# A change to a kernel

A Trainium2 kernel in raw Bass. Each change is traced through the code before it is run; then its result is given, and at the end why.

## The inputs

From the reference program:

~~~python
kernel_name = 'mk_decoder_preln_d1_seqx_r4_10c95d'
~~~

The reference program's inputs, by name, type and shape:

~~~text
x: float32 [16, 128, 512]
ctx_2048: float32 [16, 128, 512]
L0_attn_wq: float32 [2048, 512]
L0_attn_wk: float32 [2048, 512]
L0_attn_wv: float32 [2048, 512]
L0_attn_wo: float32 [512, 2048]
L0_attn_q_norm_w: float32 [128]
L0_attn_k_norm_w: float32 [128]
L0_attn_rope_cos: float32 [512, 64]
L0_attn_rope_sin: float32 [512, 64]
L0_xattn_w: float32 [512]
L0_xattn_u: float32 [512]
L0_ffn_gate_w: float32 [16, 512]
L0_ffn_w1: float32 [16, 704, 512]
L0_ffn_w2: float32 [16, 512, 352]
L0_ffn_shared_w1: float32 [1408, 512]
L0_ffn_shared_w2: float32 [512, 704]
~~~

## The kernel

This version passes the check below. Parts that the changes do not touch are left out, as marked.

~~~python
from contextlib import ExitStack
import concourse.bass as bass
from concourse import mybir
F32 = mybir.dt.float32
F32R = mybir.dt.float32r
ACT = mybir.ActivationFunctionType
ALU = mybir.AluOpType
AX = mybir.AxisListType
P = 128
B, T, D = 16, 128, 512
NH, DH = 16, 128
E, TOPK, I = 16, 6, 352
NE = E + 2
KC = D // P
HG = 2
NG = NH // HG
IP = 384
IC = IP // P
NQ = B // 2
WCOLS = KC * 2 * I + IC * D
PIECE = WCOLS // B
QK_COLS, V_COLS = KC * 512, KC * 256
W2_AT = KC * 2 * I
NSTEP_B, NSTEP_F = NG * B, NE * B
LN_EPS, RMS_EPS = 1e-5, 1e-6
SCALE, CAP = DH ** -0.5, 50.0
NEG = -1e38
TERMS = ((0, 0), (0, 1), (1, 0))
def wait(eng, sem, count):
    if not isinstance(count, int) or count > 0:
        eng.wait_ge(sem, count)
def build(nc, x, ctxT, weights, qw, kw, cos, sin, wkv_w, wkv_u, gateT, out):
    xT_att = nc.dram_tensor("xT_att", (B, P, 2 * D), F32, kind="Internal").ap()
    xT_ffn = nc.dram_tensor("xT_ffn", (B, P, 2 * D), F32, kind="Internal").ap()
    with ExitStack() as ctx:
        def sb(name, shape, dt=F32):
            return ctx.enter_context(nc.sbuf_tensor(name, shape, dt))
        def sem(name):
            return ctx.enter_context(nc.semaphore(name))
# ... lines 40 to 42 left out
        xT = sb("xT", [P, 2, 2, D], F32R)
# ... lines 44 to 51 left out
        stage = sb("stage", [P, 2, 2, D], F32R)
# ... lines 53 to 67 left out
        kS, oS, a2, e2, e2v, pS, qS, wrst = (seg(n) for n in ("kS", "oS", "a2", "e2", "e2v", "pS", "qS", "wrst"))
        dE, aA, vS = (sb(n, [P, KC * 2, T]) for n in ("dE", "aA", "vS"))
        wcol = sb("wcol", [P, KC])
        ucol = sb("ucol", [P, KC])
        gate = sb("gate", [P, KC, E])
        gate_hl = sb("gate_hl", [P, 2, KC, E], F32R)
        lg, pr, gt, eq, rank, run = (sb(n, [P, B, E]) for n in ("lg", "pr", "gt", "eq", "rank", "run"))
        m8 = sb("m8", [P, B, 8])
        mx, sm, rsm, cnt = (sb(n, [P, B]) for n in ("mx", "sm", "rsm", "cnt"))
        def flat(t):
            return t[:, :, :].rearrange("p a b -> p (a b)")
        sq, rot = flat(a2)[:, 0:512], flat(e2)[:, 0:512]
        th, ex, on = flat(e2v)[:, 0:256], flat(pS)[:, 0:256], flat(qS)[:, 0:256]
# ... lines 81 to 83 left out
        bank = [ctx.enter_context(nc.psum_tensor(f"bank{i}", [P, 512], F32)) for i in range(8)]
# ... lines 85 to 90 left out
        def wait_apart(dve, sem_, count):
            wait(dve, sem_, count)
            if not isinstance(count, int):
                sites.append(sem_)
                dve.tensor_copy(hold[:, len(sites):len(sites) + 1], hold[:, 0:1])
        def ln_stats(dve, k, b, slot, used=0):
            for j in range(2):
                dve.bn_stats(st6[:, slot, j, :], xres[:, b + j, :]).then_inc(stats_done, 1)
            for j in range(2):
                wait_apart(dve, stats_done, 2 * k + j + 1)
                dve.bn_aggr(mv[:, slot, j, :], st6[:, slot, j, :]).then_inc(aggr_done, 1)
            dve.wait_ge(aggr_done, 2 * k + 2)
            wait(dve, ln_done, used)
            dve.tensor_scalar(nmean[:, slot, :], mv[:, slot, :, 0], -1.0, None, ALU.mult).then_inc(mean_done, 1)
            dve.tensor_scalar(rstd[:, slot, :], mv[:, slot, :, 1], LN_EPS, None, ALU.add).then_inc(var_done, 1)
        def ln_pool(pool, k, slot):
            pool.wait_ge(var_done, k + 1)
            pool.tensor_tensor(rstd[:, slot, :], rstd[:, slot, :], expo[:, 0:2], ALU.pow).then_inc(rstd_done, 1)
            pool.wait_ge(mean_done, k + 1)
            pool.wait_ge(rstd_done, k + 1)
            pool.tensor_tensor(nmean[:, slot, :], nmean[:, slot, :], rstd[:, slot, :], ALU.mult).then_inc(nm_done, 1)
        def ln_norm(act, k, b, slot):
            act.wait_ge(nm_done, k + 1)
            for j in range(2):
                act.activation(xn[:, slot, j, :], xres[:, b + j, :], ACT.Identity, bias=nmean[:, slot, j:j + 1],
                               scale=rstd[:, slot, j:j + 1]).then_inc(ln_done, 1)
        def transposes(pe, out, src, done):
            for c in range(KC):
                last = pe.transpose(out[:, c * P:(c + 1) * P], src(c), ident[:, :])
            last.then_inc(done, 1)
        def piece_act(act, even, par, gpar, at):
            act.wait_ge(piece_in[par], 8 * even + 16)
            act.activation(w_hl[0][:, gpar, at], raw[:, par, :], ACT.Copy).then_inc(piece_hi, 1)
        def piece_pool(pool, number, par, gpar, at):
            pool.wait_ge(piece_hi, number + 1)
            pool.tensor_tensor(w_hl[1][:, gpar, at], raw[:, par, :], w_hl[0][:, gpar, at].bitcast(F32),
                               ALU.subtract).then_inc(piece_lo, 1)
        def looped(eng, body, n):
            body(0)
            with eng.Fori(1, n) as q:
                body(q)
        ld_x0, ld_x1, ld_x, ld_c, ld_t, consts = sem("ld_x0"), sem("ld_x1"), sem("ld_x"), sem("ld_c"), sem("ld_t"), sem("consts")
        trA, hiA, loA, stA, tabs = sem("trA"), sem("hiA"), sem("loA"), sem("stA"), sem("tabs")
        def normed_pairs(eng, step):
            step(-1, True, False)
            step(0, True, True)
            with eng.Fori(1, NQ - 1) as q:
                step(q, True, True)
            step(NQ - 1, False, True)
        with nc.Block() as block:
            @block.sync
            def _(sp):
                xt = x.rearrange("b t d -> t b d")
                for at, done in ((slice(0, 2), ld_x0), (slice(2, 4), ld_x1), (slice(4, B), ld_x)):
                    sp.dma_start(xres[:, at, :], xt[:, at, :]).then_inc(done, 16)
                for par in range(2):
                    sp.dma_start(raw[:, par, :], weights[par]).then_inc(piece_in[par], 16)
                for dst, src in ((cos_in, cos), (sin_in, sin), (qw_in, qw), (kw_in, kw)):
                    sp.dma_start(dst, src.partition_broadcast(P)).then_inc(ld_t, 16)
                for dst, src in ((wcol[:, :], wkv_w), (ucol[:, :], wkv_u), (flat(gate), gateT)):
                    sp.dma_start(dst, src).then_inc(ld_c, 16)
                def store(q):
                    for j in range(2):
                        sp.wait_ge(hiA, 2 * q + j + 1)
                        sp.wait_ge(loA, 2 * q + j + 1)
                        sp.dma_start(xT_att[2 * q + j],
                                     stage[:, j, :, :].rearrange("p h n -> p (h n)").bitcast(F32)).then_inc(stA, 16)
                with sp.Fori(0, NQ - 1) as q:
                    store(q)
                    for par in range(2):
                        sp.wait_ge(piece_lo, 2 * q + par + 1)
                        sp.dma_start(raw[:, par, :], weights[2 * q + 2 + par]).then_inc(piece_in[par], 16)
                store(NQ - 1)
                sp.wait_ge(stA, 16 * B)
            @block.scalar
            def _(act):
                def step(q, front, mid):
                    if mid:
                        for j in range(2):
                            act.wait_ge(trA, 2 * q + j + 1)
                            if j == 0:
                                wait(act, stA, 32 * q)
                            act.activation(stage[:, j, 0, :], bank[j][:, :], ACT.Copy).then_inc(hiA, 1)
                    if front:
                        ln_norm(act, q + 1, 2 * q + 2, 0)
                    if mid:
                        for par in range(2):
                            piece_act(act, 2 * q, par, 0, bass.ds((2 * q + par) * PIECE, PIECE))
                normed_pairs(act, step)
            @block.gpsimd
            def _(pool):
                pool.memset(expo[:, :], -0.5).then_inc(consts, 1)
                pool.memset(ident[:, :], 0.0).then_inc(consts, 1)
                pool.wait_ge(consts, 2)
                pool.affine_select(out=ident[:, :], in_=ident[:, :], compare_op=ALU.not_equal, fill=1.0, base=0,
                                   pattern=[[-1, P]], channel_multiplier=1).then_inc(ident_done, 1)
                pool.memset(mask[:, :, :], 1.0).then_inc(consts, 1)
                pool.memset(kscale[:, :], SCALE / CAP).then_inc(consts, 1)
                pool.memset(hold[:, :], 0.0).then_inc(consts, 1)
                pool.wait_ge(consts, 5)
                pool.affine_select(out=mask[:, :, :], in_=mask[:, :, :], compare_op=ALU.is_ge, fill=0.0, base=0,
                                   pattern=[[0, HG], [1, T]], channel_multiplier=-1).then_inc(consts, 1)
                pool.memset(comb[:, E:NE, :], 0.5).then_inc(consts, 1)
                for par in range(2):
                    pool.memset(vE[:, par, 0, :, 128:129].bitcast(F32), 1.0).then_inc(consts, 1)
                    pool.memset(vE[:, par, 0, :, 129:130].bitcast(F32), 0.0).then_inc(consts, 1)
                    pool.memset(vE[:, par, 1, :, 128:130].bitcast(F32), 0.0).then_inc(consts, 1)
                def step(q, front, mid):
                    if front:
                        ln_pool(pool, q + 1, 0)
                    if mid:
                        for par in range(2):
                            piece_pool(pool, 2 * q + par, par, 0, bass.ds((2 * q + par) * PIECE, PIECE))
                normed_pairs(pool, step)
            @block.vector
            def _(dve):
                dve.wait_ge(consts, 5)
                def step(q, front, mid):
                    if front:
                        if isinstance(q, int):
                            dve.wait_ge((ld_x0, ld_x1)[q + 1], 16)
                        else:
                            dve.wait_ge(ld_x, 16)
                        ln_stats(dve, q + 1, 2 * q + 2, 0, used=2 * q + 2)
                    if mid:
                        for j in range(2):
                            dve.wait_ge(hiA, 2 * q + j + 1)
                            dve.tensor_tensor(stage[:, j, 1, :], bank[j][:, :], stage[:, j, 0, :].bitcast(F32),
                                              ALU.subtract).then_inc(loA, 1)
                normed_pairs(dve, step)
            @block.tensor
            def _(pe):
                pe.wait_ge(ident_done, 1)
                def step(q, front, mid):
                    if front:
                        for j in range(2):
                            pe.wait_ge(ln_done, 2 * q + j + 3)
                            if mid:
                                pe.wait_ge(hiA, 2 * q + j + 1)
                                pe.wait_ge(loA, 2 * q + j + 1)
                            transposes(pe, bank[j], lambda c: xn[:, 0, j, c * P:(c + 1) * P], trA)
                normed_pairs(pe, step)
        xT_in = [sem("xT_in0"), sem("xT_in1")]
        (qk_done, s_done, ot_done, v_done, wo_done, pv_done, t_done, sq_done, th_done, ex_done, oT_hi, p_hi,
         v_hi, qkT_hi, k_out, ss_done, oT_lo, p_lo, v_lo, acc_done, rden_done, on_done, qkT_lo,
         mask_done, ms_done, pw_done, rms_done, rot_done) = (sem(n) for n in (
             "qk_done", "s_done", "ot_done", "v_done", "wo_done", "pv_done", "t_done", "sq_done", "th_done",
             "ex_done", "oT_hi", "p_hi", "v_hi", "qkT_hi", "k_out", "ss_done", "oT_lo", "p_lo", "v_lo",
             "acc_done", "rden_done", "on_done", "qkT_lo", "mask_done", "ms_done", "pw_done",
             "rms_done", "rot_done"))
        S_, OT_, V_, Y_, O_, QT_ = bank[2:8]
        heads = lambda ap: ap.rearrange("p (h n) -> p h n", h=HG)
        def attention(eng, step):
            for i in range(4):
                step(i, i % 2, i, 0, 0, 0, True, i > 0, i > 1, i > 2)
            def group(base, gp, last):
                with eng.Fori(4, B - 1, 2) as b:
                    s = eng.snap(base + b)
                    step(s, 0, b, base, gp, gp, True, True, True, True)
                    step(s + 1, 1, b + 1, base, gp, gp, True, True, True, True)
                for i in range(3 if last else 4):
                    step(base + B + i, i % 2, i, base + B, 1 - gp, gp if i < 3 else 1 - gp,
                         not last, not last or i < 1, not last or i < 2, True)
            with eng.Fori(0, NSTEP_B - 4 * B + 1, 2 * B) as base:
                group(base, 0, False)
                group(base + B, 1, False)
            group(NSTEP_B - 2 * B, 0, False)
            group(NSTEP_B - B, 1, True)
        with nc.Block() as block:
            @block.sync
            def _(sp):
                def step(s, par, b, first, fw, bw, front, mid, back, tail):
                    if not front:
                        return
                    wait(sp, v_done, s - 1)
                    sp.dma_start(xT[:, par, :, :].rearrange("p h n -> p (h n)").bitcast(F32),
                                 xT_att[b]).then_inc(xT_in[par], 16)
                    wait(sp, piece_lo, B + s - 1)
                    sp.dma_start(raw[:, par, :], weights[s + B]).then_inc(piece_in[par], 16)
                attention(sp, step)
            @block.tensor
            def _(pe):
                def step(s, par, b, first, fw, bw, front, mid, back, tail):
                    if front:
                        if isinstance(b, int) and b == 0:
                            pe.wait_ge(piece_hi, s + B)
                            pe.wait_ge(piece_lo, s + B)
                        pe.wait_ge(xT_in[par], 8 * (s - par) + 16)
                        n = 0
                        for c in range(KC):
# ... lines 281 to 340 left out
            def _(act):
                def step(s, par, b, first, fw, bw, front, mid, back, tail):
                    if front:
                        act.wait_ge(qk_done, s + 1)
                        wait(act, ss_done, s)
                        act.activation(sq, bank[par][:, :], ACT.Square).then_inc(sq_done, 1)
                    if mid:
                        act.wait_ge(t_done, s)
                        act.activation(qkT[:, 0, :], QT_[:, :], ACT.Copy).then_inc(qkT_hi, 1)
                    if front:
                        act.activation(rot[:, 256:512], bank[par][:, 256:512], ACT.Copy).then_inc(k_out, 1)
                        piece_act(act, s + B - par, par, 1 - fw, bass.ds(b * PIECE, PIECE))
                        act.wait_ge(v_done, s + 1)
                        act.activation(vE[:, par, 0, :, 0:DH], heads(V_[:, 0:256]), ACT.Copy).then_inc(v_hi, 1)
                    if back:
                        act.wait_ge(ot_done, s - 1)
                        act.activation(oT[:, 0, :, :], heads(OT_[:, 0:256]), ACT.Copy).then_inc(oT_hi, 1)
                    if mid:
                        act.wait_ge(s_done, s)
                        act.wait_ge(rms_done, s)
                        for h in range(HG):
                            act.activation(th[:, h * T:(h + 1) * T], S_[:, h * T:(h + 1) * T], ACT.Tanh,
                                           scale=rk[:, 1 - par, h:h + 1]).then_inc(th_done, 1)
                        act.wait_ge(th_done, 2 * s)
                        wait(act, p_lo, s - 1)
                        act.activation(ex, th, ACT.Exp, scale=CAP).then_inc(ex_done, 1)
                        act.wait_ge(mask_done, s)
                        act.activation(pT[:, 0, :, :], heads(ex), ACT.Copy).then_inc(p_hi, 1)
                attention(act, step)
            @block.vector
            def _(dve):
                def step(s, par, b, first, fw, bw, front, mid, back, tail):
                    if front:
                        dve.wait_ge(sq_done, s + 1)
                        dve.reduce_sum(ssq[:, :], sq.rearrange("p (g n) -> p g n", g=4), AX.X).then_inc(ss_done, 1)
                    if mid:
                        dve.wait_ge(qkT_hi, s)
                        dve.tensor_tensor(qkT[:, 1, :], QT_[:, :], qkT[:, 0, :].bitcast(F32),
                                          ALU.subtract).then_inc(qkT_lo, 1)
                    if front:
                        wait(dve, rms_done, s)
# ... lines 382 to 433 left out
            def _(pool):
                def step(s, par, b, first, fw, bw, front, mid, back, tail):
                    if front:
                        pool.wait_ge(ms_done, s + 1)
                        pool.tensor_tensor(rr[:, :], rr[:, :], expo[:, :], ALU.pow).then_inc(pw_done, 1)
                        wait(pool, th_done, 2 * s - 2)
                        pool.wait_ge(pw_done, s + 1)
                        pool.tensor_tensor(rk[:, par, :], rr[:, HG:4], kscale[:, :], ALU.mult).then_inc(rms_done, 1)
                        piece_pool(pool, s + B, par, 1 - fw, bass.ds(b * PIECE, PIECE))
                    if mid:
                        pool.wait_ge(ex_done, s)
                        pool.tensor_tensor(heads(ex), heads(ex), mask[:, :, :], ALU.mult).then_inc(mask_done, 1)
                attention(pool, step)
        (consW, trK, kT_in, o_scan, d2_done, e2a_done, d_done, emin, amin, a2_done, e2_done, aA_done, dE_done,
         v_in, e2v_done, ev_done, pscan, qscan, pm_done, qm_done, num_done, den_done, rec_done, y_done, trY,
         res_done, trX, hiW, loW, stW, gate_w, lg_done, lg_in) = (
             sem(n) for n in (
                 "consW", "trK", "kT_in", "o_scan", "d2_done", "e2a_done", "d_done", "emin", "amin", "a2_done",
                 "e2_done", "aA_done", "dE_done", "v_in", "e2v_done", "ev_done", "pscan", "qscan", "pm_done",
                 "qm_done", "num_done", "den_done", "rec_done", "y_done", "trY", "res_done", "trX", "hiW",
                 "loW", "stW", "gate_w", "lg_done", "lg_in"))
        cj = lambda t, j: t[:, :, :].rearrange("p (c j) t -> p j c t", j=2)[:, j, :, :]
        LN_W, LN_LAST = NQ, 2 * NQ - 1
        def mixed_pairs(eng, step):
            step(-1, True, False, False, False)
            step(0, True, True, False, False)
            step(1, True, True, True, False)
            with eng.Fori(2, NQ - 1) as q:
                step(q, True, True, True, True)
            step(NQ - 1, False, True, True, True)
            step(NQ, False, False, True, True)
            step(NQ + 1, False, False, False, True)
        def call_front(q):
            return LN_W + (max(2 * q + 1, 0) if isinstance(q, int) else 2 * q + 1)
        def call_back(q):
            return LN_W + (min(2 * q, LN_LAST) if isinstance(q, int) else 2 * q)
        with nc.Block() as block:
            @block.sync
            def _(sp):
                def step(q, front, mid, back, tail):
                    if front:
                        wait(sp, trY, 2 * q + 2)
                        sp.dma_start(vS[:, :, :].rearrange("p a t -> p (a t)"), ctxT[q + 1]).then_inc(v_in, 16)
                    if back:
                        for j in range(2):
                            sp.wait_ge(hiW, 2 * q + j - 1)
                            sp.wait_ge(loW, 2 * q + j - 1)
                            sp.dma_start(xT_ffn[2 * q + j - 2],
                                         stage[:, j, :, :].rearrange("p h n -> p (h n)").bitcast(F32))\
                                .then_inc(stW, 16)
                mixed_pairs(sp, step)
                sp.wait_ge(stW, 16 * B)
            @block.tensor
            def _(pe):
                def step(q, front, mid, back, tail):
                    if back:
                        for j in range(2):
                            pe.wait_ge(ln_done, 2 * call_back(q) + j + 1)
                            transposes(pe, bank[4 + j], lambda c: xn[:, 1, j, c * P:(c + 1) * P], trX)
                    if front:
                        for j in range(2):
                            pe.wait_ge(ln_done, 2 * call_front(q) + j + 1)
                            wait(pe, kT_in, 2 * q + 2)
                            transposes(pe, bank[j], lambda c: xn[:, 0, j, c * P:(c + 1) * P], trK)
                    if mid:
                        pe.wait_ge(y_done, q + 1)
                        for j in range(2):
                            transposes(pe, bank[2 + j], lambda c: vS[:, 2 * c + j, :], trY)
                    if back:
                        if isinstance(q, int) and q == 1:
                            pe.wait_ge(gate_w, 2)
                        for j in range(2):
                            pe.wait_ge(hiW, 2 * q + j - 1)
                            pe.wait_ge(loW, 2 * q + j - 1)
                            n = 0
                            for c in range(KC):
                                for a, w in TERMS:
                                    last = pe.matmul(bank[6][:, j * E:(j + 1) * E],
                                                     stage[:, j, a, c * P:(c + 1) * P], gate_hl[:, w, c, :],
                                                     start=n == 0, stop=n == 11)
                                    n += 1
                            last.then_inc(lg_done, 1)
                pe.wait_ge(gate_w, 2)
                mixed_pairs(pe, step)
            @block.scalar
            def _(act):
                act.activation(gate_hl[:, 0, :, :], gate[:, :, :], ACT.Copy).then_inc(gate_w, 1)
                def step(q, front, mid, back, tail):
                    if mid:
                        act.wait_ge(d_done, 4 * q + 4)
                        wait(act, pm_done, q)
                        act.activation(aA[:, :, :], dE[:, :, :], ACT.Relu).then_inc(amin, 1)
                        act.wait_ge(amin, q + 1)
# ... lines 527 to 535 left out
                        act.wait_ge(emin, q + 1)
                        act.activation(dE[:, :, :], dE[:, :, :], ACT.Exp, scale=-1.0).then_inc(dE_done, 1)
                    if tail:
                        act.wait_ge(lg_done, 2 * q - 2)
                        act.activation(lg[:, :, :].rearrange("p b e -> p (b e)")[:, bass.ds((2 * q - 4) * E, 2 * E)],
                                       bank[6][:, 0:2 * E], ACT.Copy).then_inc(lg_in, 1)
                    if back:
                        ln_norm(act, call_back(q), 2 * q - 2, 1)
                    if front:
                        ln_norm(act, call_front(q), 2 * q + 2, 0)
                    if back:
                        for j in range(2):
                            act.wait_ge(trX, 2 * q + j - 1)
                            if isinstance(q, int) and q == 1:
                                pass
                            elif j == 0:
                                act.wait_ge(stW, 32 * q - 32)
                            act.activation(stage[:, j, 0, :], bank[4 + j][:, :], ACT.Copy).then_inc(hiW, 1)
                    if front:
                        for j in range(2):
                            act.wait_ge(trK, 2 * q + j + 3)
                            act.activation(cj(kS, j)[:, :, 1:T + 1],
                                           bank[j][:, :].rearrange("p (c t) -> p c t", c=KC),
                                           ACT.Copy).then_inc(kT_in, 1)
                act.wait_ge(consW, 1)
                mixed_pairs(act, step)
            @block.gpsimd
            def _(pool):
                def step(q, front, mid, back, tail):
                    if mid:
                        pool.wait_ge(o_scan, q + 1)
                        pool.tensor_tensor(a2[:, :, 1:T + 1], oS[:, :, 0:T], oS[:, :, 1:T + 1],
                                           ALU.subtract).then_inc(d2_done, 1)
                        pool.tensor_tensor(e2[:, :, 1:T + 1], kS[:, :, 1:T + 1], oS[:, :, 1:T + 1],
                                           ALU.subtract).then_inc(e2a_done, 1)
                    if back:
                        ln_pool(pool, call_back(q), 1)
                    if front:
                        ln_pool(pool, call_front(q), 0)
                    if mid:
                        pool.wait_ge(e2_done, q + 1)
                        pool.wait_ge(v_in, 16 * q + 16)
                        pool.tensor_tensor(e2v[:, :, 1:T + 1], e2[:, :, 1:T + 1], vS[:, :, :],
                                           ALU.mult).then_inc(e2v_done, 1)
                        pool.wait_ge(dE_done, q + 1)
                        pool.wait_ge(e2v_done, q + 1)
                        pool.tensor_tensor(vS[:, :, :], dE[:, :, :], vS[:, :, :], ALU.mult).then_inc(ev_done, 1)
                pool.wait_ge(consW, 5)
                mixed_pairs(pool, step)
            @block.vector
            def _(dve):
                dve.memset(flat(kS), NEG).then_inc(consW, 1)
                dve.memset(flat(a2), 0.0).then_inc(consW, 1)
                dve.memset(flat(e2), 0.0).then_inc(consW, 1)
                dve.memset(flat(e2v), 0.0).then_inc(consW, 1)
                dve.memset(flat(wrst), 0.0).then_inc(consW, 1)
                dve.wait_ge(consW, 5)
                for c in range(KC):
                    seg_c = wrst[:, 2 * c:2 * c + 2, :]
                    dve.tensor_scalar(seg_c, seg_c, wcol[:, c:c + 1], None, ALU.add).then_inc(consW, 1)
                dve.wait_ge(consW, 5 + KC)
                dve.memset(wrst[:, :, 0:1], NEG).then_inc(consW, 1)
                dve.wait_ge(gate_w, 1)
                dve.tensor_tensor(gate_hl[:, 1, :, :], gate[:, :, :], gate_hl[:, 0, :, :].bitcast(F32),
                                  ALU.subtract).then_inc(gate_w, 1)
                dve.wait_ge(consW, 6 + KC)
                def step(q, front, mid, back, tail):
                    if mid:
                        dve.wait_ge(kT_in, 2 * q + 2)
# ... lines 605 to 612 left out
                    if back:
                        for j in range(2):
                            dve.wait_ge(trY, 2 * q + j - 1)
                            dve.tensor_tensor(xres[:, 2 * q + j - 2, :], xres[:, 2 * q + j - 2, :],
                                              bank[2 + j][:, :], ALU.add).then_inc(res_done, 1)
                        wait_apart(dve, res_done, 2 * q)
                        ln_stats(dve, call_back(q), 2 * q - 2, 1)
                    if front:
                        ln_stats(dve, call_front(q), 2 * q + 2, 0)
                    if mid:
                        dve.wait_ge(a2_done, KC * q + KC)
                        dve.wait_ge(e2_done, q + 1)
                        dve.tensor_tensor_scan(flat(qS), flat(a2), flat(e2), 0.0, ALU.mult, ALU.add)\
                            .then_inc(qscan, 1)
                        dve.wait_ge(aA_done, q + 1)
                        dve.wait_ge(qscan, q + 1)
                        dve.tensor_tensor(qS[:, :, 0:T], qS[:, :, 0:T], aA[:, :, :], ALU.mult).then_inc(qm_done, 1)
# ... lines 630 to 657 left out
        def routing(dve):
# ... lines 659 to 689 left out
            dve.wait_ge(sel_done, 1)
            dve.tensor_tensor(eq[:, :, :], eq[:, :, :], gt[:, :, :], ALU.add).then_inc(selg_done, 1)
            dve.wait_ge(selg_done, 1)
            dve.scalar_tensor_tensor(out=comb[:, 0:E, :].rearrange("p e b -> p b e"), in0=eq[:, :, :], scalar=0.5,
                                     in1=pr[:, :, :], op0=ALU.mult, op1=ALU.mult).then_inc(comb_done, 1)
        g_done, u_done, ht_done, yF_done, tg_done, a1_done, hid_done, hT_hi, hT_lo, added, stored = (
            sem(n) for n in ("g_done", "u_done", "ht_done", "yF_done", "tg_done", "a1_done", "hid_done", "hT_hi",
                             "hT_lo", "added", "stored"))
        fT_in = [sem("fT_in0"), sem("fT_in1")]
        GATE, UP, HT_, YF = bank[0:2], bank[2:4], bank[4], bank[5:7]
        PF = B * (NG + 1)
        def experts(eng, step):
            step(0, 0, 0, 0, 0, True, False, True)
            def group(base, gp, last, split, next_split):
                with eng.Fori(1, B - 2, 2) as b:
                    s = eng.snap(base + b)
                    step(s, 1, b, gp, gp, True, True, split)
                    step(s + 1, 0, b + 1, gp, gp, True, True, split)
                step(base + B - 1, 1, B - 1, gp, gp, True, True, split)
                step(base + B, 0, 0, 1 - gp, gp, not last, True, next_split)
            with eng.Fori(0, NSTEP_F - 4 * B + 1, 2 * B) as base:
                group(base, 0, False, True, True)
                group(base + B, 1, False, True, True)
            group(NSTEP_F - 2 * B, 0, False, True, False)
            group(NSTEP_F - B, 1, True, False, False)
        with nc.Block() as block:
            @block.sync
            def _(sp):
                def step(s, par, b, fw, bw, front, back, split):
                    if not front:
                        return
                    if split:
                        sp.wait_ge(piece_lo, PF + s - 1)
                        sp.dma_start(raw[:, par, :], weights[s + PF]).then_inc(piece_in[par], 16)
                    else:
                        sp.wait_ge(u_done, s - 1)
                    sp.dma_start(xT[:, par, :, :].rearrange("p h n -> p (h n)").bitcast(F32),
                                 xT_ffn[b]).then_inc(fT_in[par], 16)
                experts(sp, step)
            @block.tensor
            def _(pe):
                def first(s, par, fw, half, out, done):
                    n = 0
                    for c in range(KC):
                        for a, w in TERMS:
                            at = c * 2 * I + half * I
                            last = pe.matmul(out[:, 0:I], xT[:, par, a, c * P:(c + 1) * P],
                                             w_hl[w][:, fw, at:at + I], start=n == 0, stop=n == 11)
                            n += 1
                    last.then_inc(done, 1)
                def step(s, par, b, fw, bw, front, back, split):
                    if front:
                        if isinstance(b, int) and b == 0:
                            pe.wait_ge(piece_hi, s + PF)
                            pe.wait_ge(piece_lo, s + PF)
                        pe.wait_ge(fT_in[par], 8 * (s - par) + 16)
                        first(s, par, fw, 0, GATE[par], g_done)
                    if back:
                        pe.wait_ge(hid_done, s)
                        for c in range(IC):
                            last = pe.transpose(HT_[:, c * P:(c + 1) * P], hid[:, c * P:(c + 1) * P], ident[:, :])
                        last.then_inc(ht_done, 1)
                    if front:
                        first(s, par, fw, 1, UP[par], u_done)
                    if back:
                        pe.wait_ge(hT_hi, s)
                        pe.wait_ge(hT_lo, s)
                        n = 0
                        for c in range(IC):
                            for a, w in TERMS:
                                at = W2_AT + c * D
                                last = pe.matmul(YF[1 - par][:, :], hT[:, a, c * P:(c + 1) * P],
                                                 w_hl[w][:, bw, at:at + D], start=n == 0, stop=n == 3 * IC - 1)
                                n += 1
                        last.then_inc(yF_done, 1)
                experts(pe, step)
            @block.scalar
            def _(act):
                def step(s, par, b, fw, bw, front, back, split):
                    if back:
                        act.wait_ge(ht_done, s)
                        act.activation(hT[:, 0, :], HT_[:, 0:IP], ACT.Copy).then_inc(hT_hi, 1)
                    if front:
                        act.wait_ge(g_done, s + 1)
                        wait(act, a1_done, s)
                        act.activation(tg, GATE[par][:, 0:I], ACT.Tanh, scale=0.5).then_inc(tg_done, 1)
                    if front and split:
                        act.wait_ge(u_done, s + 1)
                        piece_act(act, s + PF - par, par, 1 - fw, bass.ds(b * PIECE, PIECE))
                act.wait_ge(lgs_done, 1)
                act.activation(pr[:, :, :], lg[:, :, :], ACT.Exp).then_inc(ex16, 1)
                experts(act, step)
            @block.gpsimd
            def _(pool):
                def step(s, par, b, fw, bw, front, back, split):
                    if front and split:
                        piece_pool(pool, s + PF, par, 1 - fw, bass.ds(b * PIECE, PIECE))
                experts(pool, step)
                with pool.Fori(0, B) as b:
                    pool.wait_ge(added, b + NSTEP_F - B + 1)
                    pool.dma_start(out[b], xres[:, b, :]).then_inc(stored, 16)
                pool.wait_ge(stored, 16 * B)
            @block.vector
            def _(dve):
                dve.memset(hid[:, I:IP], 0.0)
                routing(dve)
                def step(s, par, b, fw, bw, front, back, split):
                    if back:
                        dve.wait_ge(hT_hi, s)
                        dve.tensor_tensor(hT[:, 1, :], HT_[:, 0:IP], hT[:, 0, :].bitcast(F32),
                                          ALU.subtract).then_inc(hT_lo, 1)
                    if front:
                        dve.wait_ge(tg_done, s + 1)
                        dve.scalar_tensor_tensor(out=a1, in0=tg, scalar=1.0, in1=GATE[par][:, 0:I], op0=ALU.add,
                                                 op1=ALU.mult).then_inc(a1_done, 1)
                        if isinstance(s, int) and s == 0:
                            dve.wait_ge(comb_done, 1)
                        dve.wait_ge(u_done, s + 1)
                        dve.wait_ge(a1_done, s + 1)
                        wait(dve, ht_done, s)
                        dve.scalar_tensor_tensor(out=hid[:, 0:I], in0=UP[par][:, 0:I],
                                                 scalar=flat(comb)[:, bass.ds(s, 1)], in1=a1, op0=ALU.mult,
                                                 op1=ALU.mult).then_inc(hid_done, 1)
                    if back:
                        dve.wait_ge(yF_done, s)
                        bb = b - 1 if not isinstance(b, int) else (b - 1) % B
                        dve.tensor_tensor(xres[:, bb, :], xres[:, bb, :], YF[1 - par][:, :],
                                          ALU.add).then_inc(added, 1)
                experts(dve, step)
def kernel(**inputs):
# ... lines 820 to 839 left out
    for up, down in zip(ups, downs):
# ... lines 841 to 856 left out
    for name, v in arrays.items():
        v = np.ascontiguousarray(v)
        feed[f"in_{name}"] = v
        args.append(nc.dram_tensor(f"in_{name}", v.shape, mybir.dt.from_np(v.dtype), kind="ExternalInput").ap())
    args.append(nc.dram_tensor("out_x", (B, T, D), F32, kind="ExternalOutput").ap())
# ... lines 862 to 865 left out
~~~

## The check

Each version is built for the chip and then run in the instruction-level simulator with its race detector on. The run must end, and the outputs must be finite and agree with the reference within bounds. A version can fail by a data race, a semaphore race, a deadlock, NaN or inf, wrong values, a read of memory that it has not written, or a refusal by the build. The simulator fills memory that was never written with NaN and refuses most reads of bytes that still belong to an earlier tile.

## Change 1, to the kernel above

~~~diff
--- before.py
+++ after.py
@@ -130,13 +130,18 @@
             with eng.Fori(1, n) as q:
                 body(q)
         ld_x0, ld_x1, ld_x, ld_c, ld_t, consts = sem("ld_x0"), sem("ld_x1"), sem("ld_x"), sem("ld_c"), sem("ld_t"), sem("consts")
+        decay, gate_w = sem("decay"), sem("gate_w")
+        xT_in = [sem("xT_in0"), sem("xT_in1")]
         trA, hiA, loA, stA, tabs = sem("trA"), sem("hiA"), sem("loA"), sem("stA"), sem("tabs")
         def normed_pairs(eng, step):
-            step(-1, True, False)
-            step(0, True, True)
-            with eng.Fori(1, NQ - 1) as q:
-                step(q, True, True)
-            step(NQ - 1, False, True)
+            step(-1, 1, True, False)
+            step(0, 0, True, True)
+            with eng.Fori(1, NQ - 2, 2) as q:
+                step(q, 1, True, True)
+                step(q + 1, 0, True, True)
+            step(NQ - 1, 1, False, True)
+        staging = [xT, stage]
+        flat_tile = lambda t: t.rearrange("p h n -> p (h n)").bitcast(F32)
         with nc.Block() as block:
             @block.sync
             def _(sp):
@@ -149,34 +154,43 @@
                     sp.dma_start(dst, src.partition_broadcast(P)).then_inc(ld_t, 16)
                 for dst, src in ((wcol[:, :], wkv_w), (ucol[:, :], wkv_u), (flat(gate), gateT)):
                     sp.dma_start(dst, src).then_inc(ld_c, 16)
-                def store(q):
+                def store(q, par):
                     for j in range(2):
                         sp.wait_ge(hiA, 2 * q + j + 1)
                         sp.wait_ge(loA, 2 * q + j + 1)
-                        sp.dma_start(xT_att[2 * q + j],
-                                     stage[:, j, :, :].rearrange("p h n -> p (h n)").bitcast(F32)).then_inc(stA, 16)
-                with sp.Fori(0, NQ - 1) as q:
-                    store(q)
+                        sp.dma_start(xT_att[2 * q + j], flat_tile(staging[par][:, j, :, :])).then_inc(stA, 16)
+                def fetch(q):
                     for par in range(2):
                         sp.wait_ge(piece_lo, 2 * q + par + 1)
                         sp.dma_start(raw[:, par, :], weights[2 * q + 2 + par]).then_inc(piece_in[par], 16)
-                store(NQ - 1)
+                store(0, 0)
+                fetch(0)
+                with sp.Fori(1, NQ - 2, 2) as q:
+                    store(q, 1)
+                    fetch(q)
+                    store(q + 1, 0)
+                    fetch(q + 1)
+                store(NQ - 1, 1)
                 sp.wait_ge(stA, 16 * B)
+                for b in range(2):
+                    sp.dma_start(flat_tile(xT[:, b, :, :]), xT_att[b]).then_inc(xT_in[b], 16)
             @block.scalar
             def _(act):
-                def step(q, front, mid):
+                def step(q, par, front, mid):
                     if mid:
                         for j in range(2):
                             act.wait_ge(trA, 2 * q + j + 1)
-                            if j == 0:
-                                wait(act, stA, 32 * q)
-                            act.activation(stage[:, j, 0, :], bank[j][:, :], ACT.Copy).then_inc(hiA, 1)
+                            if j == 0 and not (isinstance(q, int) and q < 2):
+                                act.wait_ge(stA, 32 * q - 32)
+                            act.activation(staging[par][:, j, 0, :], bank[j][:, :], ACT.Copy).then_inc(hiA, 1)
                     if front:
                         ln_norm(act, q + 1, 2 * q + 2, 0)
                     if mid:
-                        for par in range(2):
-                            piece_act(act, 2 * q, par, 0, bass.ds((2 * q + par) * PIECE, PIECE))
+                        for i in range(2):
+                            piece_act(act, 2 * q, i, 0, bass.ds((2 * q + i) * PIECE, PIECE))
                 normed_pairs(act, step)
+                act.wait_ge(ld_c, 48)
+                act.activation(gate_hl[:, 0, :, :], gate[:, :, :], ACT.Copy).then_inc(gate_w, 1)
             @block.gpsimd
             def _(pool):
                 pool.memset(expo[:, :], -0.5).then_inc(consts, 1)
@@ -195,17 +209,17 @@
                     pool.memset(vE[:, par, 0, :, 128:129].bitcast(F32), 1.0).then_inc(consts, 1)
                     pool.memset(vE[:, par, 0, :, 129:130].bitcast(F32), 0.0).then_inc(consts, 1)
                     pool.memset(vE[:, par, 1, :, 128:130].bitcast(F32), 0.0).then_inc(consts, 1)
-                def step(q, front, mid):
+                def step(q, par, front, mid):
                     if front:
                         ln_pool(pool, q + 1, 0)
                     if mid:
-                        for par in range(2):
-                            piece_pool(pool, 2 * q + par, par, 0, bass.ds((2 * q + par) * PIECE, PIECE))
+                        for i in range(2):
+                            piece_pool(pool, 2 * q + i, i, 0, bass.ds((2 * q + i) * PIECE, PIECE))
                 normed_pairs(pool, step)
             @block.vector
             def _(dve):
                 dve.wait_ge(consts, 5)
-                def step(q, front, mid):
+                def step(q, par, front, mid):
                     if front:
                         if isinstance(q, int):
                             dve.wait_ge((ld_x0, ld_x1)[q + 1], 16)
@@ -215,13 +229,24 @@
                     if mid:
                         for j in range(2):
                             dve.wait_ge(hiA, 2 * q + j + 1)
-                            dve.tensor_tensor(stage[:, j, 1, :], bank[j][:, :], stage[:, j, 0, :].bitcast(F32),
-                                              ALU.subtract).then_inc(loA, 1)
+                            dve.tensor_tensor(staging[par][:, j, 1, :], bank[j][:, :],
+                                              staging[par][:, j, 0, :].bitcast(F32), ALU.subtract).then_inc(loA, 1)
                 normed_pairs(dve, step)
+                dve.memset(flat(wrst), 0.0).then_inc(decay, 1)
+                dve.wait_ge(decay, 1)
+                dve.wait_ge(ld_c, 48)
+                for c in range(KC):
+                    seg_c = wrst[:, 2 * c:2 * c + 2, :]
+                    dve.tensor_scalar(seg_c, seg_c, wcol[:, c:c + 1], None, ALU.add).then_inc(decay, 1)
+                dve.wait_ge(decay, 1 + KC)
+                dve.memset(wrst[:, :, 0:1], NEG).then_inc(decay, 1)
+                dve.wait_ge(gate_w, 1)
+                dve.tensor_tensor(gate_hl[:, 1, :, :], gate[:, :, :], gate_hl[:, 0, :, :].bitcast(F32),
+                                  ALU.subtract).then_inc(gate_w, 1)
             @block.tensor
             def _(pe):
                 pe.wait_ge(ident_done, 1)
-                def step(q, front, mid):
+                def step(q, par, front, mid):
                     if front:
                         for j in range(2):
                             pe.wait_ge(ln_done, 2 * q + j + 3)
@@ -230,7 +255,6 @@
                                 pe.wait_ge(loA, 2 * q + j + 1)
                             transposes(pe, bank[j], lambda c: xn[:, 0, j, c * P:(c + 1) * P], trA)
                 normed_pairs(pe, step)
-        xT_in = [sem("xT_in0"), sem("xT_in1")]
         (qk_done, s_done, ot_done, v_done, wo_done, pv_done, t_done, sq_done, th_done, ex_done, oT_hi, p_hi,
          v_hi, qkT_hi, k_out, ss_done, oT_lo, p_lo, v_lo, acc_done, rden_done, on_done, qkT_lo,
          mask_done, ms_done, pw_done, rms_done, rot_done) = (sem(n) for n in (
@@ -239,6 +263,8 @@
              "acc_done", "rden_done", "on_done", "qkT_lo", "mask_done", "ms_done", "pw_done",
              "rms_done", "rot_done"))
         S_, OT_, V_, Y_, O_, QT_ = bank[2:8]
+        v_in = sem("v_in")
+        LN_W, LN_LAST = NQ, 2 * NQ - 1
         heads = lambda ap: ap.rearrange("p (h n) -> p h n", h=HG)
         def attention(eng, step):
             for i in range(4):
@@ -262,12 +288,13 @@
                 def step(s, par, b, first, fw, bw, front, mid, back, tail):
                     if not front:
                         return
-                    wait(sp, v_done, s - 1)
-                    sp.dma_start(xT[:, par, :, :].rearrange("p h n -> p (h n)").bitcast(F32),
-                                 xT_att[b]).then_inc(xT_in[par], 16)
+                    if not (isinstance(s, int) and s < 2):
+                        sp.wait_ge(v_done, s - 1)
+                        sp.dma_start(flat_tile(xT[:, par, :, :]), xT_att[b]).then_inc(xT_in[par], 16)
                     wait(sp, piece_lo, B + s - 1)
                     sp.dma_start(raw[:, par, :], weights[s + B]).then_inc(piece_in[par], 16)
                 attention(sp, step)
+                sp.dma_start(vS[:, :, :].rearrange("p a t -> p (a t)"), ctxT[0]).then_inc(v_in, 16)
             @block.tensor
             def _(pe):
                 def step(s, par, b, first, fw, bw, front, mid, back, tail):
@@ -367,9 +394,13 @@
                         act.wait_ge(mask_done, s)
                         act.activation(pT[:, 0, :, :], heads(ex), ACT.Copy).then_inc(p_hi, 1)
                 attention(act, step)
+                ln_norm(act, LN_W, 0, 0)
             @block.vector
             def _(dve):
                 def step(s, par, b, first, fw, bw, front, mid, back, tail):
+                    if isinstance(s, int) and s == NSTEP_B + 1:
+                        dve.wait_ge(acc_done, NSTEP_B - 3)
+                        ln_stats(dve, LN_W, 0, 0)
                     if front:
                         dve.wait_ge(sq_done, s + 1)
                         dve.reduce_sum(ssq[:, :], sq.rearrange("p (g n) -> p g n", g=4), AX.X).then_inc(ss_done, 1)
@@ -444,16 +475,17 @@
                         pool.wait_ge(ex_done, s)
                         pool.tensor_tensor(heads(ex), heads(ex), mask[:, :, :], ALU.mult).then_inc(mask_done, 1)
                 attention(pool, step)
+                ln_pool(pool, LN_W, 0)
         (consW, trK, kT_in, o_scan, d2_done, e2a_done, d_done, emin, amin, a2_done, e2_done, aA_done, dE_done,
-         v_in, e2v_done, ev_done, pscan, qscan, pm_done, qm_done, num_done, den_done, rec_done, y_done, trY,
-         res_done, trX, hiW, loW, stW, gate_w, lg_done, lg_in) = (
+         e2v_done, ev_done, pscan, qscan, pm_done, qm_done, num_done, den_done, rec_done, y_done, trY,
+         res_done, trX, hiW, loW, stW, lg_done, lg_in) = (
              sem(n) for n in (
                  "consW", "trK", "kT_in", "o_scan", "d2_done", "e2a_done", "d_done", "emin", "amin", "a2_done",
-                 "e2_done", "aA_done", "dE_done", "v_in", "e2v_done", "ev_done", "pscan", "qscan", "pm_done",
+                 "e2_done", "aA_done", "dE_done", "e2v_done", "ev_done", "pscan", "qscan", "pm_done",
                  "qm_done", "num_done", "den_done", "rec_done", "y_done", "trY", "res_done", "trX", "hiW",
-                 "loW", "stW", "gate_w", "lg_done", "lg_in"))
+                 "loW", "stW", "lg_done", "lg_in"))
+        fT_in = [sem("fT_in0"), sem("fT_in1")]
         cj = lambda t, j: t[:, :, :].rearrange("p (c j) t -> p j c t", j=2)[:, j, :, :]
-        LN_W, LN_LAST = NQ, 2 * NQ - 1
         def mixed_pairs(eng, step):
             step(-1, True, False, False, False)
             step(0, True, True, False, False)
@@ -471,8 +503,8 @@
             @block.sync
             def _(sp):
                 def step(q, front, mid, back, tail):
-                    if front:
-                        wait(sp, trY, 2 * q + 2)
+                    if front and mid:
+                        sp.wait_ge(trY, 2 * q + 2)
                         sp.dma_start(vS[:, :, :].rearrange("p a t -> p (a t)"), ctxT[q + 1]).then_inc(v_in, 16)
                     if back:
                         for j in range(2):
@@ -482,6 +514,8 @@
                                          stage[:, j, :, :].rearrange("p h n -> p (h n)").bitcast(F32))\
                                 .then_inc(stW, 16)
                 mixed_pairs(sp, step)
+                for b in range(2):
+                    sp.dma_start(flat_tile(xT[:, b, :, :]), xT_ffn[b]).then_inc(fT_in[b], 16)
                 sp.wait_ge(stW, 16 * B)
             @block.tensor
             def _(pe):
@@ -500,8 +534,6 @@
                         for j in range(2):
                             transposes(pe, bank[2 + j], lambda c: vS[:, 2 * c + j, :], trY)
                     if back:
-                        if isinstance(q, int) and q == 1:
-                            pe.wait_ge(gate_w, 2)
                         for j in range(2):
                             pe.wait_ge(hiW, 2 * q + j - 1)
                             pe.wait_ge(loW, 2 * q + j - 1)
@@ -513,11 +545,9 @@
                                                      start=n == 0, stop=n == 11)
                                     n += 1
                             last.then_inc(lg_done, 1)
-                pe.wait_ge(gate_w, 2)
                 mixed_pairs(pe, step)
             @block.scalar
             def _(act):
-                act.activation(gate_hl[:, 0, :, :], gate[:, :, :], ACT.Copy).then_inc(gate_w, 1)
                 def step(q, front, mid, back, tail):
                     if mid:
                         act.wait_ge(d_done, 4 * q + 4)
@@ -541,7 +571,7 @@
                                        bank[6][:, 0:2 * E], ACT.Copy).then_inc(lg_in, 1)
                     if back:
                         ln_norm(act, call_back(q), 2 * q - 2, 1)
-                    if front:
+                    if front and mid:
                         ln_norm(act, call_front(q), 2 * q + 2, 0)
                     if back:
                         for j in range(2):
@@ -557,7 +587,6 @@
                             act.activation(cj(kS, j)[:, :, 1:T + 1],
                                            bank[j][:, :].rearrange("p (c t) -> p c t", c=KC),
                                            ACT.Copy).then_inc(kT_in, 1)
-                act.wait_ge(consW, 1)
                 mixed_pairs(act, step)
             @block.gpsimd
             def _(pool):
@@ -570,7 +599,7 @@
                                            ALU.subtract).then_inc(e2a_done, 1)
                     if back:
                         ln_pool(pool, call_back(q), 1)
-                    if front:
+                    if front and mid:
                         ln_pool(pool, call_front(q), 0)
                     if mid:
                         pool.wait_ge(e2_done, q + 1)
@@ -580,25 +609,13 @@
                         pool.wait_ge(dE_done, q + 1)
                         pool.wait_ge(e2v_done, q + 1)
                         pool.tensor_tensor(vS[:, :, :], dE[:, :, :], vS[:, :, :], ALU.mult).then_inc(ev_done, 1)
-                pool.wait_ge(consW, 5)
                 mixed_pairs(pool, step)
             @block.vector
             def _(dve):
-                dve.memset(flat(kS), NEG).then_inc(consW, 1)
-                dve.memset(flat(a2), 0.0).then_inc(consW, 1)
-                dve.memset(flat(e2), 0.0).then_inc(consW, 1)
-                dve.memset(flat(e2v), 0.0).then_inc(consW, 1)
-                dve.memset(flat(wrst), 0.0).then_inc(consW, 1)
-                dve.wait_ge(consW, 5)
-                for c in range(KC):
-                    seg_c = wrst[:, 2 * c:2 * c + 2, :]
-                    dve.tensor_scalar(seg_c, seg_c, wcol[:, c:c + 1], None, ALU.add).then_inc(consW, 1)
-                dve.wait_ge(consW, 5 + KC)
-                dve.memset(wrst[:, :, 0:1], NEG).then_inc(consW, 1)
-                dve.wait_ge(gate_w, 1)
-                dve.tensor_tensor(gate_hl[:, 1, :, :], gate[:, :, :], gate_hl[:, 0, :, :].bitcast(F32),
-                                  ALU.subtract).then_inc(gate_w, 1)
-                dve.wait_ge(consW, 6 + KC)
+                dve.memset(kS[:, :, 0:1], NEG).then_inc(consW, 1)
+                for t in (a2, e2, e2v):
+                    dve.memset(t[:, :, 0:1], 0.0).then_inc(consW, 1)
+                dve.wait_ge(consW, 4)
                 def step(q, front, mid, back, tail):
                     if mid:
                         dve.wait_ge(kT_in, 2 * q + 2)
@@ -617,7 +634,7 @@
                                               bank[2 + j][:, :], ALU.add).then_inc(res_done, 1)
                         wait_apart(dve, res_done, 2 * q)
                         ln_stats(dve, call_back(q), 2 * q - 2, 1)
-                    if front:
+                    if front and mid:
                         ln_stats(dve, call_front(q), 2 * q + 2, 0)
                     if mid:
                         dve.wait_ge(a2_done, KC * q + KC)
@@ -695,7 +712,6 @@
         g_done, u_done, ht_done, yF_done, tg_done, a1_done, hid_done, hT_hi, hT_lo, added, stored = (
             sem(n) for n in ("g_done", "u_done", "ht_done", "yF_done", "tg_done", "a1_done", "hid_done", "hT_hi",
                              "hT_lo", "added", "stored"))
-        fT_in = [sem("fT_in0"), sem("fT_in1")]
         GATE, UP, HT_, YF = bank[0:2], bank[2:4], bank[4], bank[5:7]
         PF = B * (NG + 1)
         def experts(eng, step):
@@ -723,8 +739,8 @@
                         sp.dma_start(raw[:, par, :], weights[s + PF]).then_inc(piece_in[par], 16)
                     else:
                         sp.wait_ge(u_done, s - 1)
-                    sp.dma_start(xT[:, par, :, :].rearrange("p h n -> p (h n)").bitcast(F32),
-                                 xT_ffn[b]).then_inc(fT_in[par], 16)
+                    if not (isinstance(s, int) and s < 2):
+                        sp.dma_start(flat_tile(xT[:, par, :, :]), xT_ffn[b]).then_inc(fT_in[par], 16)
                 experts(sp, step)
             @block.tensor
             def _(pe):
~~~

### Trace

1. Hunks in order.
- Block 1 `normed_pairs`: steps now carry `par`. Staging alternates between `xT` (par 0) and `stage` (par 1). `gate_w` and `xT_in` are created earlier, and `decay` is new.
- Block 1 sync: `store(q, par)` and `fetch(q)`, then prefetch of `xT_att[0..1]` into `xT` on `xT_in`.
- Block 1 scalar: the `stA` wait becomes `32 * q - 32`; `gate_hl` high half after `ld_c`.
- Block 1 gpsimd: rename only. Vector: writes to `staging[par]`, then `wrst` and the low half of `gate_hl`. Tensor: signature only.
- Block 2: SP skips the `xT` load for int `s < 2` and prefetches `vS` on `v_in`. The layer norm call `LN_W` moves to the end of attention on act, dve and pool.
- Block 3: semaphore lists, `front and mid` guards, prefetch of `xT_ffn[0..1]` on `fT_in`, removed `gate_w`/`consW` waits, smaller memsets.
- Experts: SP skips the `xT` load for int `s < 2`.

2. Trip counts in block 1. NQ = 8. `eng.Fori(1, NQ - 2, 2)` gives q = 1, 3, 5, so the steps are -1, 0, 1..6, 7. The parity is 1 for odd q and 0 for even q, and SP's `store` calls use the same parity. `fetch` runs for 0, 1..6, which is the old range. The renamed `i` loops keep the same indices.

3. Reuse of a staging slot in block 1. Step q overwrites the slot stored at q-2. Stores 0..q-2 are 2(q-1) DMAs, or 32q-32 increments, so the number is right as a total. At q = 1 the wait is for 0. At q = 2 it is for 32, the two stores of pair 0.

Can increments other than those two meet 32? `store(1, 1)` waits for hiA >= 3 and loA >= 3 for its first DMA, and 4 for the second. Act produces hiA 3 and 4 in step 1, before its step 2 wait, and dve follows with loA. SP has no `stA` wait between `store(0, 0)`, `fetch(0)` and `store(1, 1)`. All four DMAs can therefore be in flight, all on `stA`, when act waits for 32.

Thirty-two can then be made of, say, 10 + 10 from pair 0 and 12 from pair 1, while a pair 0 store is still reading `xT`. The Trainium skill, on DMA, states that completion is not FIFO per issuing engine, and that two DMAs in flight on one semaphore can satisfy a wait before the earlier one has landed; it asks for one semaphore per in-flight slot. Both stores being on SP's queue gives no cover.

The old wait, `32 * q`, equalled everything issued by then, so it was exact. The new one is not, at every q from 2 to 7. Act's write into `staging[par]` is then also unordered with the older store's read. This is a finding.

4. End of block 1. `sp.wait_ge(stA, 16 * B)` is 256, all 16 stores, and exact. The prefetch into `xT[:, 0]` and `xT[:, 1]` follows it, so both the source DRAM and the old staging bytes are free. In attention, s = 0 and 1 are Python ints from `for i in range(4)`, so the skip works. PE waits `8 * (s - par) + 16` = 16 on each, and s = 2 and 3 add the second 16 after `v_done` 1 and 2. The counts match.

5. Moved constants. `gate_hl` high is written after `ld_c` >= 48, all three loads; the low half waits for `gate_w` 1. The `wrst` sequence waits for decay 1, then 5, and for `ld_c`. Their readers are in block 3, behind the block boundary. The allocation of `wrst` is left out (`seg`), so aliasing cannot be read there.

6. Early layer norm. NSTEP_B = 128; s = 129 is an int in the last `group` tail. The last-group accumulations into `xres` 0 and 1 belong to s = 112 and 113, so `acc_done` >= 125 covers them, given the tail's three-step lag. In `ln_stats` with k = 8, `stats_done` goes from 16 to 17 and 18, waited as 17 and 18. `ln_pool` waits for `var_done` 9, `ln_norm` for `nm_done` 9. PE in mixed step -1 waits for `ln_done` 17 and 18, which the act tail supplies. Guards `front and mid` drop only the q = -1 call, so no call is doubled.

7. `vS` and `v_in`. The first load gives 16; mixed steps q = 0.. add one each after `trY` 2q+2. Pool waits for 16q+16, exact. Whether left-out views use `vS` during attention is not visible.

8. Smaller memsets. Columns 1..T of `kS`, `a2`, `e2` and `e2v` are written by act or pool, and column 0 by dve before `dve.wait_ge(consW, 4)`. The row width lies in the left-out `seg`; with T+1 columns everything read is written. The removed act and pool waits guarded whole-tile memsets that no longer overlap their writes.

9. `fT_in` prefetch. SP passes `hiW` >= 15 before storing pair 7; act raised it after `stW` >= 224, which is all 14 earlier stores. `xT_ffn[0]` and `[1]` have therefore landed. Each `fT_in[b]` gets 16.

10. Is the matching skip in `experts` taken for both s = 0 and s = 1? `step(0, 0, ...)` passes an int, so s = 0 is skipped. Then `group(base, ...)` runs inside `with eng.Fori(0, ...) as base`, and s = 1 comes from `s = eng.snap(base + b)` with b = 1. That is not an int, so `isinstance(s, int) and s < 2` is false. SP loads `xT[:, 1]` from `xT_ffn[1]` a second time and adds another 16 to `fT_in[1]`.

PE at s = 1 waits `8 * (1 - 1) + 16` = 16, met by the prefetch, while the second DMA may be writing the bytes its matmuls read. At s = 3 PE waits 32, which the two copies of batch 1 already satisfy, so it need not wait for batch 3's load. From there every odd step runs one load ahead. No other line restores the order: PE waits on the piece semaphores only at int b == 0. This is a second, certain fault: unordered access to `xT[:, 1]`, with a semaphore met by the wrong increments, and possibly stale rows.

11. Weighing. The experts fault occurs on every run, in the last block. The `stA` fault is met earlier, in block 1, as soon as q = 2: a wait for 32 while 64 increments may be outstanding on that semaphore. A checker that asks which increments can meet a wait would stop there. If the simulator takes same-queue DMAs as completing in order, the first report would instead be the data race on `xT[:, 1]`, or its `fT_in[1]` wait. The forecast is failure, most likely as a semaphore race on `stA`.

Verdict before the run: it fails with a semaphore race (chance of passing: 3 in 100).

### Result

The version failed with a data race.

~~~text
RaceCondition: Single-core race (core 0)
WRITE(xT) without proper synchronization with prior op WRITE(xT) that updates fT_in1 to 16, but this WRITE only waited on fT_in1 >= 0. Both are SDMA packets (numbered per (queue, engine) ring, over the whole run, in the order their producers registered them): prior is packets on HWDGE queue of SP (qSPDynamicHW) engines 0,1,2,3,4,5,6,7,8,9,10,11,12,13,14,15 (#323 on engine 0); current is packets on HWDGE queue of SP (qSPDynamicHW) engines 0,1,2,3,4,5,6,7,8,9,10,11,12,13,14,15 (#326 on engine 0): same ring (engine 0), but no packet from #323 up to (not including) #326 carries DMB or WB, and a bi [cut]
Prior Instruction I-4725 :  SP DMACopy out=[dt.float32@xT_set+1024:[[2048, 128], [1, 1024]]] in=[dt.float32@xT_ffn_set+131072:[[1024, 128], [1, 1024]]] queue=qSPDynamicHW mode=Copy oob_is_err=True cce_op=AluOpType.bypass single_packet=False ant_dge_precooked=True  update:S[fT_in1]+=16
Current Instruction I-5609 :  SP DMACopy out=[dt.float32@xT_set+1024:[[2048, 128], [1, 1024]], R64[SP_bcreg0_lo:SP_bcreg0_hi]] in=[dt.float32@xT_ffn_set:R[SP_tmp_5607][[1024, 128], [1, 1024]], R64[SP_bcreg0_lo:SP_bcreg0_hi]] queue=qSPDynamicHW mode=Copy oob_is_err=True cce_op=AluOpType.bypass single_packet=False ant_dge_precooked=True  update:S[fT_in1]+=16
~~~

## Trying a fix

Step 10 found it: I-4725 is the `xT_ffn[1]` prefetch, I-5609 the register-indexed reload at s = 1, both raising `fT_in1` (message cut). Each slot needs one first load. The integer skip reaches only s = 0, so prefetching slot 0 alone repairs this without peeling loops.

~~~diff
--- before.py
+++ after.py
@@ -515,6 +515,5 @@
                                 .then_inc(stW, 16)
                 mixed_pairs(sp, step)
-                for b in range(2):
-                    sp.dma_start(flat_tile(xT[:, b, :, :]), xT_ffn[b]).then_inc(fT_in[b], 16)
+                sp.dma_start(flat_tile(xT[:, 0, :, :]), xT_ffn[0]).then_inc(fT_in[0], 16)
                 sp.wait_ge(stW, 16 * B)
             @block.tensor
~~~

Slot 0 gets 16 from its prefetch and is skipped at s = 0. Slot 1 gets its first 16 from the load at s = 1, and 32 only at s = 3, matching the PE waits and the earlier kernel. No space or semaphore is added. The remaining risk is the shared `stA` count of step 3: the run got past block 1 without naming it, but a later semaphore check might. A pass is likely. Chance of passing: 87 in 100.

The patched version passed the check.

The run confirms step 10's cause. The patch cures the fault: slot 1 of `xT` again has one load per odd step, and `fT_in[1]` rises by 16 for each. It gives up half of the `fT_in` prefetch, which peeling step 1 out of both nested `Fori` loops would have kept. The shared `stA` count named above as the remaining risk is covered by an earlier wait of act on `piece_in`, as the hindsight shows. The patched version was not run on a chip.

## Why change 1 failed

Two DMA writes to the same bytes need an order between them. The Trainium skill, on DMA engines, states that sharing a queue gives none; the issuer has to wait for the first write's completion. Before the change SP loaded one slot in each step, and its `piece_lo` wait, which follows act's `u_done` wait, or without `split` its own `u_done` wait, put each reload after the reads of the slot's previous rows.

A chip is harmed too. The two writes carry the same data, but the surplus 16 also lets PE's wait at s = 3 pass before batch 3's load, so matmuls can read stale rows.

The trace in hindsight. Step 10 found the cause; step 11 went wrong by ranking "a semaphore race on `stA`" first. It assumed that all 64 increments can be outstanding at act's `stA` wait of 32, and missed the earlier wait of act on `piece_in`. The failing run got past block 1 to the experts without such a report, and the patched version passes with `act.wait_ge(stA, 32 * q - 32)` unchanged. A certain fault should have outranked that one.

Step 3 is right that the count alone is not exact: pair 1's increments are ordered neither after the wait nor, across engines, after those of pair 0. It is wrong that a pair 0 store can still be reading `xT` when act overwrites it, and that act's write is unordered with the older store's read. In step q - 1 `piece_act` waits for `piece_in` >= 16 * q, which needs both loads of `fetch(q - 2)`. SP issues these after `store(q - 2)` on the same queue, and within one ring a later packet's write comes after an earlier packet's read. Once those loads have landed on all 16 engines, the older stores have read their slot, whatever the `stA` wait counts. This rests on the weight loads using every ring that the stores use; the declaration of `raw` and the shape of `weights` are left out, so that is inferred from their 128 partitions.

Step 9 holds: at act's wait for pair 7 only 14 stores can be issued, so `stW` >= 224 is exact there, and batches 0 and 1 have landed. Step 10's "every odd step runs one load ahead" is a permission for PE, not a certainty.

To carry over. When a prologue load is skipped by `isinstance(s, int)`, list which steps each schedule really passes as Python ints; a helper whose first four steps are ints and one where, of the early steps, only the first is an int skip different steps under the same test, and the prefetch has to match the steps really skipped.
